# A change to a kernel

A Trainium2 kernel in Tile for eight cores. Each change is traced through the code before it is run; then its result is given, and at the end why.

## The inputs

From the reference program:

~~~python
kernel_name = 'mk_conv_preact_d2_conv_nchw128_c6f1c3'
~~~

The reference program's inputs, by name, type and shape, before any split over the cores:

~~~text
x: bfloat16 [104, 128, 16, 16]
L0_conv_w_in: bfloat16 [384, 128]
L0_conv_b_in: bfloat16 [384]
L0_conv_w_out: bfloat16 [128, 128]
L0_conv_b_out: bfloat16 [128]
L1_conv_w_down: bfloat16 [128, 128, 9]
L1_conv_w_up: bfloat16 [128, 128, 9]
L1_conv_w_right: bfloat16 [128, 128, 9]
L1_conv_w_left: bfloat16 [128, 128, 9]
~~~

## The kernel

This version passes the check below.

~~~python
import math
import concourse.bass as bass
import concourse.tile as tile
from concourse import mybir
from concourse.kernels.custom_comms.operand import get_peer_info
from concourse.libnrt import PhysicalAddress, logical_to_physical_core_id
AF = mybir.ActivationFunctionType
ALU = mybir.AluOpType
F32 = mybir.dt.float32
BF16 = mybir.dt.bfloat16
PSUM = bass.MemoryType.PSUM
ET = mybir.EngineType
NH = 4
DH = 32
L = 256
NT = 21
NO = 13
SHIFT = 82.0
RING = lambda i, j: 2 + 8 * i + j % 8
NODES0 = (
    [RING(0, j) for j in range(4)]
    + [RING(1, j) for j in range(4)]
    + [RING(2, j) for j in range(4)]
    + [0]
    + [RING(0, 4), RING(0, 7), 1, RING(1, 4), RING(1, 7), RING(2, 4), RING(2, 7), RING(2, 6)]
)
def mirror(n):
    if n < 2:
        return 1 - n
    i, j = divmod(n - 2, 8)
    return RING(2 - i, j + 4)
NODES1 = [mirror(n) for n in NODES0]
def neighbours(n):
    if n == 0:
        return [RING(2, j) for j in (0, 2, 4, 6)]
    if n == 1:
        return [RING(0, j) for j in (0, 2, 4, 6)]
    i, j = divmod(n - 2, 8)
    out = [RING(i, j - 1), RING(i, j + 1)]
    if i > 0:
        out.append(RING(i - 1, j))
    if i < 2:
        out.append(RING(i + 1, j))
    if j % 2 == 0 and i == 0:
        out.append(1)
    if j % 2 == 0 and i == 2:
        out.append(0)
    return out
EDGES = [[NODES0.index(m) for m in neighbours(NODES0[t])] for t in range(NO)]
for _t in range(NO):
    assert sorted(NODES1[s] for s in EDGES[_t]) == sorted(neighbours(NODES1[_t]))
GROUPS = [(0, 4), (4, 5), (9, 4)]
BLOCKS = [(0, 4), (4, 4), (13, 3), (16, 2), (8, 5), (18, 3)]
ORDER = [1, 2, 0, 3] + list(range(4, NO))
RANK = {i: k for k, (b, n) in enumerate(BLOCKS) for i in range(b, b + n)}
def input_shard_spec():
    return {"x": (("core_a", "core_b"), None, None, None)}
def runs(first, count):
    out = []
    k = first
    while k < first + count:
        n = 1
        while (
            k + n < first + count
            and NODES0[k + n] == NODES0[k] + n
            and NODES1[k + n] == NODES1[k] + n
        ):
            n += 1
        out.append((k, n, NODES0[k], NODES1[k]))
        k += n
    return out
def physical(logical, arm):
    return PhysicalAddress.from_phys(logical_to_physical_core_id(logical, arm.node_id_4), node_id=arm.node_id_4)
def dma_mask(logical, arm):
    return get_peer_info(physical(logical, arm), physical(logical - logical % 8, arm)).peer_dma_mask
def kernel(tc, ins, outs):
    nc = tc.nc
    x, out = ins["x"], outs[0]
    pid = nc.sync.partition_id()
    half = pid % 2
    with (
        tc.tile_pool(name="const", bufs=1) as cp,
        tc.tile_pool(name="work", bufs=2) as wp,
        tc.tile_pool(name="psum", bufs=1, space=PSUM) as pp,
    ):
        X = cp.tile([128, NT, L], BF16, name="X")
        for b0, bn in BLOCKS:
            for k, n, n0, n1 in runs(b0, bn):
                off = n0 + half * (n1 - n0)
                nc.sync.dma_start(
                    out=X[:, k : k + n, :],
                    in_=x[bass.ds(off, n)].rearrange("n c h w -> c n (h w)"),
                )
        w_in = cp.tile([128, 3, 128], BF16, name="w_in")
        nc.scalar.dma_start(out=w_in[:], in_=ins["L0_conv_w_in"][:, :].rearrange("(g o) c -> o g c", g=3))
        b_in = cp.tile([128, 3, 1], BF16, name="b_in")
        nc.scalar.dma_start(out=b_in[:], in_=ins["L0_conv_b_in"][:].rearrange("(g o u) -> o g u", g=3, u=1))
        w_o = cp.tile([128, 128], BF16, name="w_o")
        nc.gpsimd.dma_start(out=w_o[:], in_=ins["L0_conv_w_out"][:, :])
        b_o = cp.tile([128, 1], BF16, name="b_o")
        nc.gpsimd.dma_start(out=b_o[:], in_=ins["L0_conv_b_out"][:].rearrange("(o u) -> o u", u=1))
        wc = cp.tile([128, 4, 128, 9], BF16, name="wc")
        gmat = cp.tile([128, 32, 4], F32, name="gmat")
        nc.gpsimd.memset(gmat[:], 0.25)
        nc.gpsimd.affine_select(
            out=gmat[:], in_=gmat[:], compare_op=ALU.is_ge, fill=0.0, base=0,
            pattern=[[-4, 32], [0, 4]], channel_multiplier=1,
        )
        nc.gpsimd.affine_select(
            out=gmat[:], in_=gmat[:], compare_op=ALU.is_ge, fill=0.0, base=3,
            pattern=[[4, 32], [0, 4]], channel_multiplier=-1,
        )
        ident = cp.tile([128, 128], BF16, name="ident")
        nc.gpsimd.memset(ident[:], 0.0)
        nc.gpsimd.affine_select(
            out=ident[:], in_=ident[:], compare_op=ALU.not_equal, fill=1.0, base=0,
            pattern=[[-1, 128]], channel_multiplier=1,
        )
        mhalf = cp.tile([128, 5], F32, name="mhalf")
        nc.gpsimd.memset(mhalf[:], -0.5)
        V = cp.tile([128, NT, 2, NH, DH + 1], BF16, name="V")
        nc.gpsimd.memset(V[:, :, :, :, DH : DH + 1], 1.0)
        for p, k in enumerate(("L1_conv_w_down", "L1_conv_w_up", "L1_conv_w_right", "L1_conv_w_left")):
            nc.gpsimd.dma_start(out=wc[:, p], in_=ins[k][:, :, :])
        bq = cp.tile([128, 1], F32, name="bq")
        nc.vector.tensor_copy(bq[:], b_in[:, 0])
        def bank(shape, name, dt=F32, tag="C"):
            return pp.tile(shape, dt, name=name, tag=tag)
        def two_banks(shape, name, dt=F32):
            return pp.tile(shape, dt, name=name, tag="S", bufs=3)
        wt = cp.tile([128, 4, 128], BF16, name="wt")
        ps = two_banks([128, 3, 128], "ps_w", BF16)
        for g in range(3):
            nc.tensor.transpose(ps[:, g], w_in[:, g], ident[:])
        nc.scalar.copy(wt[:, 0:3], ps[:])
        wqT, wkT, wvT, woT = (wt[:, g] for g in range(4))
        bo = cp.tile([128, 1], F32, name="bo")
        def output_weights():
            po = bank([128, 128], "ps_wo", BF16)
            nc.tensor.transpose(po[:], w_o[:], ident[:])
            nc.vector.tensor_copy(wt[:, 3], po[:])
            psb = bank([128, 1], "ps_b")
            nc.tensor.matmul(psb[:], lhsT=woT, rhs=b_in[:, 2], start=True, stop=True)
            nc.vector.tensor_tensor(bo[:], psb[:], b_o[:], op=ALU.add)
        def norm_coeffs(st, n, tag):
            sq = wp.tile([128, n], F32, name="sq_" + tag, tag="sq", bufs=3)
            nc.vector.tensor_tensor(sq[:], st[:, :, 0], st[:, :, 0], op=ALU.mult)
            nc.vector.tensor_tensor(st[:, :, 1], sq[:], st[:, :, 1], op=ALU.add)
            gp = bank([128, n, 2], "gp_" + tag)
            nc.tensor.matmul(gp[:], lhsT=gmat[:].rearrange("p a b -> p (a b)"), rhs=st, start=True, stop=True)
            gm = wp.tile([128, n, 2], F32, name="gm_" + tag, tag="gm", bufs=3)
            nc.vector.tensor_copy(gm[:], gp[:])
            var = wp.tile([128, n], F32, name="var_" + tag, tag="var", bufs=3)
            nc.vector.tensor_tensor(var[:], gm[:, :, 0], gm[:, :, 0], op=ALU.mult)
            nc.vector.scalar_tensor_tensor(
                var[:], in0=gm[:, :, 1], scalar=1e-5, in1=var[:], op0=ALU.add, op1=ALU.subtract
            )
            nc.vector.tensor_scalar(var[:], var[:], 1e-5, None, op0=ALU.max)
            sc = wp.tile([128, n], F32, name="sc_" + tag, tag="sc", bufs=3)
            nc.gpsimd.tensor_tensor(sc[:], var[:], mhalf[:, :n], op=ALU.pow)
            sh = wp.tile([128, n], F32, name="sh_" + tag, tag="sh", bufs=3)
            nc.vector.scalar_tensor_tensor(sh[:], in0=gm[:, :, 0], scalar=-1.0, in1=sc[:], op0=ALU.mult, op1=ALU.mult)
            return sc, sh
        xn = cp.tile([128, NT, L], BF16, name="xn")
        kT = cp.tile([128, NT, L], BF16, name="kT")
        qT = cp.tile([128, NO, L], BF16, name="qT")
        def block_norm(bi):
            b0, bn = BLOCKS[bi]
            st = wp.tile([128, bn, 2], F32, name="st%d" % bi, tag="st", bufs=3)
            for i in range(bn):
                s6 = wp.tile([128, 6], F32, name="s6", tag="s6", bufs=4)
                nc.vector.bn_stats(s6[:], X[:, b0 + i, :])
                nc.vector.bn_aggr(st[:, i], s6[:])
            sc, sh = norm_coeffs(st[:], bn, "b%d" % bi)
            for i in range(bn):
                nc.vector.tensor_scalar(
                    xn[:, b0 + i, :], X[:, b0 + i, :], sc[:, i : i + 1], sh[:, i : i + 1],
                    op0=ALU.mult, op1=ALU.add,
                )
        def project(a, cn, early=False):
            new = two_banks if early else bank
            pk = new([128, cn, L], "pk")
            for u in range(0, cn, 2):
                w = min(2, cn - u)
                nc.tensor.matmul(pk[:, u : u + w], lhsT=wkT, rhs=xn[:, a + u : a + u + w], start=True, stop=True)
            if early:
                nc.scalar.copy(kT[:, a : a + cn], pk[:])
            else:
                nc.vector.tensor_copy(kT[:, a : a + cn], pk[:])
            if a < NO:
                pq = new([128, cn, L], "pq")
                for u in range(0, cn, 2):
                    w = min(2, cn - u)
                    nc.tensor.matmul(pq[:, u : u + w], lhsT=wqT, rhs=xn[:, a + u : a + u + w], start=True, stop=True)
                nc.vector.tensor_scalar(qT[:, a : a + cn], pq[:], bq[:], None, op0=ALU.add)
            pv = new([128, 2 * cn, 128], "pv")
            for u in range(2 * cn):
                nc.tensor.matmul(
                    pv[:, u], lhsT=xn[:, a + u // 2, (u % 2) * 128 : (u % 2) * 128 + 128], rhs=wvT,
                    start=True, stop=True,
                )
            nc.vector.tensor_copy(
                V[:, a : a + cn].rearrange("p n c h d -> p (n c) h d")[:, :, :, 0:DH],
                pv[:].rearrange("p u (h d) -> p u h d", h=NH),
            )
        def block(bi):
            b0, bn = BLOCKS[bi]
            block_norm(bi)
            step = 4 if bi == 0 else 2
            for c0 in range(0, bn, step):
                project(b0 + c0, min(step, bn - c0), early=bi == 0)
        x1 = cp.tile([128, NO, L], BF16, name="x1")
        st2 = cp.tile([128, NO, 2], F32, name="st2")
        rz = cp.tile([128, NO, 2, NH, 1], F32, name="rz")
        inv = 1.0 / math.sqrt(DH)
        exps = []
        def scores(t, s):
            S = [two_banks([128, 2, 2, L], "S") for _ in range(2)]
            for ch in range(2):
                for h in range(NH):
                    r = slice(32 * h, 32 * h + 32)
                    m = nc.tensor.matmul(
                        S[h // 2][:, h % 2, ch], lhsT=kT[r, s, ch * 128 : ch * 128 + 128], rhs=qT[r, t, :],
                        start=True, stop=True,
                    )
            return S
        def attend(t):
            O = pp.tile([128, 2, NH, DH + 1], F32, name="O", tag="O")
            edges = sorted(EDGES[t], key=lambda s: RANK[s])
            first = True
            for s in edges:
                S = scores(t, s)
                for hp in range(2):
                    P = wp.tile([128, 2, 2, L], BF16, name="P", tag="P", bufs=6)
                    nc.scalar.activation(P[:], S[hp][:], AF.Exp, scale=inv, bias=-SHIFT)
                    for ch in range(2):
                        for h in range(2):
                            for qc in range(2):
                                nc.tensor.matmul(
                                    O[:, qc, 2 * hp + h, :],
                                    lhsT=P[:, h, ch, qc * 128 : qc * 128 + 128],
                                    rhs=V[:, s, ch, 2 * hp + h, :],
                                    start=first, stop=s == edges[-1] and ch == 1, skip_group_check=True,
                                )
                                first = False
            nc.vector.reciprocal(rz[:, t], O[:, :, :, DH : DH + 1])
            A = wp.tile([128, 2, NH, DH], BF16, name="A", tag="A")
            nc.vector.tensor_tensor(A[:], O[:, :, :, 0:DH], rz[:, t].to_broadcast([128, 2, NH, DH]), op=ALU.mult)
            pt = bank([128, 2, 128], "pt", BF16, tag="O")
            for qc in range(2):
                nc.tensor.transpose(pt[:, qc], A[:, qc].rearrange("p h d -> p (h d)"), ident[:])
            AT = wp.tile([128, L], BF16, name="AT", tag="AT")
            nc.vector.tensor_copy(AT[:], pt[:].rearrange("p a b -> p (a b)"))
            po = bank([128, L], "po", tag="O")
            nc.tensor.matmul(po[:], lhsT=woT, rhs=AT[:], start=True, stop=True)
            nc.vector.scalar_tensor_tensor(x1[:, t], in0=po[:], scalar=bo[:], in1=X[:, t], op0=ALU.add, op1=ALU.add)
            s6 = wp.tile([128, 6], F32, name="s6b", tag="s6", bufs=4)
            nc.vector.bn_stats(s6[:], x1[:, t])
            nc.vector.bn_aggr(st2[:, t], s6[:])
        wcT = cp.tile([128, 4, 9, 128], BF16, name="wcT")
        def conv_weights(p):
            for k0, kn in ((0, 5), (5, 4)):
                pw = bank([128, kn, 128], "pw", BF16)
                for k in range(kn):
                    nc.tensor.transpose(pw[:, k], wc[:, p, :, k0 + k], ident[:])
                nc.vector.tensor_copy(wcT[:, p, k0 : k0 + kn], pw[:])
        Y = [cp.tile([128, 16, n, 16], BF16, name="Y%d" % g) for g, (_, n) in enumerate(GROUPS)]
        Y2 = [cp.tile([128, 16, n, 16], BF16, name="Y2%d" % g) for g, (_, n) in enumerate(GROUPS)]
        R = [cp.tile([128, n, 16, 16], BF16, name="R%d" % g) for g, (_, n) in enumerate(GROUPS)]
        TAPS = [4, 3, 5, 2, 6, 1, 7, 0, 8]
        def normalize2(g):
            a, n = GROUPS[g]
            sc, sh = norm_coeffs(st2[:, a : a + n], n, "g%d" % g)
            for i in range(n):
                nc.vector.tensor_scalar(
                    Y[g][:, :, i, :], x1[:, a + i].rearrange("p (h w) -> p h w", h=16),
                    sc[:, i : i + 1], sh[:, i : i + 1], op0=ALU.mult, op1=ALU.add,
                )
        def step(new, g, p, prev, cur, dst):
            n = GROUPS[g][1]
            pc = new([128, n, 16], "pc")
            for i, k in enumerate(TAPS):
                d = k - 4
                lo, hi = max(0, -d), min(16, 16 - d)
                nc.tensor.matmul(
                    pc[:, :, lo:hi], lhsT=wcT[:, p, k], rhs=prev[:, :, lo + d : hi + d],
                    start=i == 0, stop=i == 8,
                )
            nc.vector.scalar_tensor_tensor(dst, in0=pc[:], scalar=0.0, in1=cur, op0=ALU.max, op1=ALU.add)
        def conv_step(g, k, new=bank):
            y, y2 = Y[g], Y2[g]
            p, i = k // 15, k % 15 + 1
            r = 15 - i
            if p == 0:
                step(new, g, 0, y[:, i - 1], y[:, i], y[:, i])
            elif p == 1:
                step(new, g, 1, y[:, r + 1], y[:, r], y[:, r])
            elif p == 2:
                if i == 1:
                    nc.vector.tensor_copy(y2[:, 0], y[:, :, :, 0].rearrange("p h n -> p n h"))
                step(new, g, 2, y2[:, i - 1], y[:, :, :, i].rearrange("p h n -> p n h"), y2[:, i])
            else:
                step(new, g, 3, y2[:, r + 1], y2[:, r], y2[:, r])
                if r == 8:
                    residual(nc.gpsimd, g, 8, 8)
                elif r == 4:
                    residual(nc.gpsimd, g, 4, 4)
                elif r == 0:
                    residual(nc.vector, g, 0, 4)
        def residual(eng, g, w0, wn):
            a, n = GROUPS[g]
            eng.tensor_tensor(
                R[g][:, :, :, w0 : w0 + wn],
                x1[:, a : a + n].rearrange("p n (h w) -> p n h w", h=16)[:, :, :, w0 : w0 + wn],
                Y2[g][:, w0 : w0 + wn, :, :].rearrange("p w n h -> p n h w"),
                op=ALU.add,
            )
        block(0)
        block(1)
        block(2)
        output_weights()
        attend(1)
        attend(2)
        block(3)
        attend(0)
        block(4)
        attend(3)
        block(5)
        for p in range(4):
            conv_weights(p)
        normalize2(0)
        for t in range(4, 9):
            attend(t)
        for t in range(9, 13):
            attend(t)
        EARLY = 12
        for k in range(60):
            conv_step(0, k)
        normalize2(1)
        for k in range(EARLY):
            conv_step(1, k)
        normalize2(2)
        for k in range(60):
            if k + EARLY < 60:
                conv_step(1, k + EARLY, two_banks)
            conv_step(2, k, two_banks)
        def store(g, r, src):
            a, n = GROUPS[g]
            for k, m, n0, n1 in runs(a, n):
                o = 26 * (r // 2) + (n0 if r % 2 == 0 else n1)
                nc.sync.dma_start(
                    out=out[o : o + m].rearrange("n c h w -> c n (h w)"), in_=src[:, k - a : k - a + m, :]
                )
        G = [cp.tile([128, 8, n * L], BF16, name="G%d" % g) for g, (_, n) in enumerate(GROUPS)]
        with tc.collective(replica_groups=[list(range(8))], shared_outs=[t[:] for t in G], sems=3) as cc:
            for g, (a, n) in enumerate(GROUPS):
                recv = cc.sems[g]
                for arm in tc.SwitchCoreId([ET.Pool], n=128):
                    rank = arm.logical % 8
                    if rank == 0:
                        masks = [dma_mask(arm.logical + r, arm) for r in range(1, 8)]
                        cc.wait_entry_barrier(synchronizes=[G[g][:]])
                        cc.wait_inc(recv, sum(bin(m).count("1") for m in masks), acquire=[G[g][:]])
                        continue
                    to = physical(arm.logical - rank, arm)
                    cc.remote_dma(
                        G[g][:, rank], R[g][:].rearrange("p n h w -> p (n h w)"),
                        remote_sem=recv, pid=to.pnc, routing_id=to.rid, dma_engine_mask=dma_mask(arm.logical, arm),
                    )
        for g, (a, n) in enumerate(GROUPS):
            store(g, 0, R[g][:].rearrange("p n h w -> p n (h w)"))
        with tc.If(pid == 0):
            for g, (a, n) in enumerate(GROUPS):
                for r in range(1, 8):
                    store(g, r, G[g][:, r].rearrange("p (n l) -> p n l", n=n))
~~~

## The check

Each version is built for the chip and then run in the instruction-level simulator with its race detector on. The run must end, and the outputs must be finite and agree with the reference within bounds. A version can fail by a data race, a semaphore race, a deadlock, NaN or inf, wrong values, a read of memory that it has not written, or a refusal by the build. The simulator fills memory that was never written with NaN and refuses most reads of bytes that still belong to an earlier tile. Tile gives a tile its slot at its first write; tiles of one tag take their slots in the order in which the code first writes them, while other ready work may be reordered; a deadlock over slots is found when the kernel is built.

## Change 1, to the kernel above

~~~diff
--- before.py
+++ after.py
@@ -50,7 +50,7 @@
 for _t in range(NO):
     assert sorted(NODES1[s] for s in EDGES[_t]) == sorted(neighbours(NODES1[_t]))
 GROUPS = [(0, 4), (4, 5), (9, 4)]
-BLOCKS = [(0, 4), (4, 4), (13, 3), (16, 2), (8, 5), (18, 3)]
+BLOCKS = [(0, 2), (2, 2), (4, 4), (13, 3), (16, 2), (8, 5), (18, 3)]
 ORDER = [1, 2, 0, 3] + list(range(4, NO))
 RANK = {i: k for k, (b, n) in enumerate(BLOCKS) for i in range(b, b + n)}
 def input_shard_spec():
@@ -177,38 +177,28 @@
                     xn[:, b0 + i, :], X[:, b0 + i, :], sc[:, i : i + 1], sh[:, i : i + 1],
                     op0=ALU.mult, op1=ALU.add,
                 )
-        def project(a, cn, early=False):
-            new = two_banks if early else bank
-            pk = new([128, cn, L], "pk")
-            for u in range(0, cn, 2):
-                w = min(2, cn - u)
-                nc.tensor.matmul(pk[:, u : u + w], lhsT=wkT, rhs=xn[:, a + u : a + u + w], start=True, stop=True)
-            if early:
-                nc.scalar.copy(kT[:, a : a + cn], pk[:])
+        def project(kind, a, cn, new=None):
+            p = (new or bank)([128, cn * L], "p" + kind)
+            if kind == "v":
+                p = p[:].rearrange("p (u c) -> p u c", c=128)
+                for u in range(2 * cn):
+                    nc.tensor.matmul(
+                        p[:, u], lhsT=xn[:, a + u // 2, (u % 2) * 128 : (u % 2) * 128 + 128], rhs=wvT,
+                        start=True, stop=True,
+                    )
+                nc.vector.tensor_copy(
+                    V[:, a : a + cn].rearrange("p n c h d -> p (n c) h d")[:, :, :, 0:DH],
+                    p.rearrange("p u (h d) -> p u h d", h=NH),
+                )
+                return
+            w, dst = (wkT, kT) if kind == "k" else (wqT, qT)
+            nc.tensor.matmul(p[:], lhsT=w, rhs=xn[:, a : a + cn], start=True, stop=True)
+            if kind == "k" and new:
+                nc.scalar.copy(dst[:, a : a + cn], p[:])
+            elif kind == "k":
+                nc.vector.tensor_copy(dst[:, a : a + cn], p[:])
             else:
-                nc.vector.tensor_copy(kT[:, a : a + cn], pk[:])
-            if a < NO:
-                pq = new([128, cn, L], "pq")
-                for u in range(0, cn, 2):
-                    w = min(2, cn - u)
-                    nc.tensor.matmul(pq[:, u : u + w], lhsT=wqT, rhs=xn[:, a + u : a + u + w], start=True, stop=True)
-                nc.vector.tensor_scalar(qT[:, a : a + cn], pq[:], bq[:], None, op0=ALU.add)
-            pv = new([128, 2 * cn, 128], "pv")
-            for u in range(2 * cn):
-                nc.tensor.matmul(
-                    pv[:, u], lhsT=xn[:, a + u // 2, (u % 2) * 128 : (u % 2) * 128 + 128], rhs=wvT,
-                    start=True, stop=True,
-                )
-            nc.vector.tensor_copy(
-                V[:, a : a + cn].rearrange("p n c h d -> p (n c) h d")[:, :, :, 0:DH],
-                pv[:].rearrange("p u (h d) -> p u h d", h=NH),
-            )
-        def block(bi):
-            b0, bn = BLOCKS[bi]
-            block_norm(bi)
-            step = 4 if bi == 0 else 2
-            for c0 in range(0, bn, step):
-                project(b0 + c0, min(step, bn - c0), early=bi == 0)
+                nc.vector.tensor_scalar(dst[:, a : a + cn], p[:], bq[:], None, op0=ALU.add)
         x1 = cp.tile([128, NO, L], BF16, name="x1")
         st2 = cp.tile([128, NO, 2], F32, name="st2")
         rz = cp.tile([128, NO, 2, NH, 1], F32, name="rz")
@@ -224,33 +214,33 @@
                         start=True, stop=True,
                     )
             return S
-        def attend(t):
-            O = pp.tile([128, 2, NH, DH + 1], F32, name="O", tag="O")
-            edges = sorted(EDGES[t], key=lambda s: RANK[s])
-            first = True
-            for s in edges:
-                S = scores(t, s)
-                for hp in range(2):
-                    P = wp.tile([128, 2, 2, L], BF16, name="P", tag="P", bufs=6)
-                    nc.scalar.activation(P[:], S[hp][:], AF.Exp, scale=inv, bias=-SHIFT)
-                    for ch in range(2):
-                        for h in range(2):
-                            for qc in range(2):
-                                nc.tensor.matmul(
-                                    O[:, qc, 2 * hp + h, :],
-                                    lhsT=P[:, h, ch, qc * 128 : qc * 128 + 128],
-                                    rhs=V[:, s, ch, 2 * hp + h, :],
-                                    start=first, stop=s == edges[-1] and ch == 1, skip_group_check=True,
-                                )
-                                first = False
+        def exp(S):
+            P = wp.tile([128, 2, 2, L], BF16, name="P", tag="P", bufs=6)
+            nc.scalar.activation(P[:], S[:], AF.Exp, scale=inv, bias=-SHIFT)
+            return P
+        def weigh(O, P, s, hp, first, last):
+            for ch in range(2):
+                for h in range(2):
+                    for qc in range(2):
+                        nc.tensor.matmul(
+                            O[:, qc, 2 * hp + h, :],
+                            lhsT=P[:, h, ch, qc * 128 : qc * 128 + 128],
+                            rhs=V[:, s, ch, 2 * hp + h, :],
+                            start=first and ch + h + qc == 0, stop=last and ch == 1, skip_group_check=True,
+                        )
+        def divide(t, O):
             nc.vector.reciprocal(rz[:, t], O[:, :, :, DH : DH + 1])
             A = wp.tile([128, 2, NH, DH], BF16, name="A", tag="A")
             nc.vector.tensor_tensor(A[:], O[:, :, :, 0:DH], rz[:, t].to_broadcast([128, 2, NH, DH]), op=ALU.mult)
+            return A
+        def flip(A):
             pt = bank([128, 2, 128], "pt", BF16, tag="O")
             for qc in range(2):
                 nc.tensor.transpose(pt[:, qc], A[:, qc].rearrange("p h d -> p (h d)"), ident[:])
             AT = wp.tile([128, L], BF16, name="AT", tag="AT")
             nc.vector.tensor_copy(AT[:], pt[:].rearrange("p a b -> p (a b)"))
+            return AT
+        def output(t, AT):
             po = bank([128, L], "po", tag="O")
             nc.tensor.matmul(po[:], lhsT=woT, rhs=AT[:], start=True, stop=True)
             nc.vector.scalar_tensor_tensor(x1[:, t], in0=po[:], scalar=bo[:], in1=X[:, t], op0=ALU.add, op1=ALU.add)
@@ -258,12 +248,11 @@
             nc.vector.bn_stats(s6[:], x1[:, t])
             nc.vector.bn_aggr(st2[:, t], s6[:])
         wcT = cp.tile([128, 4, 9, 128], BF16, name="wcT")
-        def conv_weights(p):
-            for k0, kn in ((0, 5), (5, 4)):
-                pw = bank([128, kn, 128], "pw", BF16)
-                for k in range(kn):
-                    nc.tensor.transpose(pw[:, k], wc[:, p, :, k0 + k], ident[:])
-                nc.vector.tensor_copy(wcT[:, p, k0 : k0 + kn], pw[:])
+        def conv_weights(p, k0, kn):
+            pw = bank([128, kn, 128], "pw", BF16)
+            for k in range(kn):
+                nc.tensor.transpose(pw[:, k], wc[:, p, :, k0 + k], ident[:])
+            nc.vector.tensor_copy(wcT[:, p, k0 : k0 + kn], pw[:])
         Y = [cp.tile([128, 16, n, 16], BF16, name="Y%d" % g) for g, (_, n) in enumerate(GROUPS)]
         Y2 = [cp.tile([128, 16, n, 16], BF16, name="Y2%d" % g) for g, (_, n) in enumerate(GROUPS)]
         R = [cp.tile([128, n, 16, 16], BF16, name="R%d" % g) for g, (_, n) in enumerate(GROUPS)]
@@ -315,35 +304,206 @@
                 Y2[g][:, w0 : w0 + wn, :, :].rearrange("p w n h -> p n h w"),
                 op=ALU.add,
             )
-        block(0)
-        block(1)
-        block(2)
-        output_weights()
-        attend(1)
-        attend(2)
-        block(3)
-        attend(0)
-        block(4)
-        attend(3)
-        block(5)
-        for p in range(4):
-            conv_weights(p)
-        normalize2(0)
-        for t in range(4, 9):
-            attend(t)
-        for t in range(9, 13):
-            attend(t)
-        EARLY = 12
-        for k in range(60):
-            conv_step(0, k)
-        normalize2(1)
-        for k in range(EARLY):
-            conv_step(1, k)
-        normalize2(2)
-        for k in range(60):
-            if k + EARLY < 60:
-                conv_step(1, k + EARLY, two_banks)
-            conv_step(2, k, two_banks)
+        edges = [(t, s) for t in ORDER for s in sorted(EDGES[t], key=lambda s: RANK[s])]
+        NE = len(edges)
+        def program():
+            HOP = 65
+            TAIL = 158 + HOP
+            DTAIL = 92 + HOP
+            pe = act = dve = 0.0
+            c_free = o_free = 0.0
+            conv_bank = {}
+            exp_end = {}
+            units = {}
+            usable = {}
+            def on_dve(at, ns):
+                nonlocal dve
+                dve = max(dve, at) + ns
+                return dve
+            block_norm(0)
+            block_norm(1)
+            for b in (0, 1):
+                a, n = BLOCKS[b]
+                project("k", a, n, two_banks)
+                project("q", a, n, two_banks)
+                project("v", a, n, two_banks)
+                for i in range(a, a + n):
+                    for kind in "kqv":
+                        usable[kind, i] = 0.0
+            block_norm(2)
+            setup = []
+            def norm(bi):
+                def run():
+                    block_norm(bi)
+                    b0, bn = BLOCKS[bi]
+                    t = on_dve(pe, 600 * bn + 700) + 1300
+                    for i in range(b0, b0 + bn):
+                        usable["x", i] = t
+                    return 60
+                setup.append((None, run))
+            def proj(kinds, a, n):
+                for kind in kinds:
+                    def run(kind=kind):
+                        nonlocal c_free
+                        project(kind, a, n)
+                        ns = 120 * n if kind == "v" else 70 * n
+                        c_free = on_dve(pe + ns + TAIL, 70 + 270 * n) + HOP
+                        for i in range(a, a + n):
+                            usable[kind, i] = c_free + 92
+                        return ns
+                    setup.append((("x", a), run))
+            def weights(p, k0, kn):
+                def run():
+                    nonlocal c_free
+                    conv_weights(p, k0, kn)
+                    c_free = on_dve(pe + 56 * kn + TAIL, 70 + 134 * kn) + HOP
+                    return 56 * kn
+                setup.append((None, run))
+            def wout():
+                nonlocal c_free
+                output_weights()
+                c_free = on_dve(pe + 500, 300) + HOP
+                return 500
+            for i in range(4, 8):
+                usable["x", i] = 0.0
+            proj("kv", 4, 2)
+            proj("kv", 6, 2)
+            norm(3)
+            proj("kv", 13, 2)
+            proj("kv", 15, 1)
+            setup.append((None, wout))
+            norm(4)
+            norm(5)
+            proj("q", 4, 2)
+            proj("q", 6, 2)
+            proj("kv", 16, 2)
+            proj("kv", 8, 2)
+            norm(6)
+            proj("kv", 10, 2)
+            proj("kv", 12, 1)
+            for p in range(4):
+                weights(p, 0, 5)
+                weights(p, 5, 4)
+            proj("q", 8, 2)
+            proj("q", 10, 2)
+            proj("q", 12, 1)
+            proj("kv", 18, 2)
+            proj("kv", 20, 1)
+            nb = 0
+            nav = 0
+            O = A = AT = None
+            o_at = 0.0
+            finishing = None
+            chains = {}
+            x1_at = {}
+            normed = set()
+            done = set()
+            def conv_ns(g):
+                n = GROUPS[g][1]
+                return 9 * max(25.5, n * 13.8 / 1.95 + 2.5)
+            while len(done) < len(GROUPS):
+                options = []
+                tb = deadline = 1e12
+                if nb < NE:
+                    t, s = edges[nb]
+                    ok = ("k", s) in usable and ("q", t) in usable
+                    if ok:
+                        need = [usable["k", s], usable["q", t]] + [exp_end.get(2 * nb - k, 0.0) + HOP for k in (2, 3)]
+                        tb = max(need)
+                        deadline = act - TAIL - 480
+                        def burst():
+                            nonlocal nb, act
+                            S = scores(*edges[nb])
+                            for u in range(2):
+                                act = max(act, pe + 480 + TAIL) + 904
+                                exp_end[2 * nb + u] = act
+                                units[2 * nb + u] = exp(S[u])
+                            nb += 1
+                            return 480
+                        options.append((tb, 0, 480, burst))
+                if nav < 2 * nb and finishing is None:
+                    t, s = edges[nav // 2]
+                    if ("v", s) in usable:
+                        first = nav == 0 or (nav % 2 == 0 and edges[nav // 2 - 1][0] != t)
+                        last = nav % 2 == 1 and (nav // 2 + 1 == NE or edges[nav // 2 + 1][0] != t)
+                        at = max(exp_end[nav] + HOP, usable["v", s], o_free if first else 0.0)
+                        def weighing(first=first, last=last, t=t, s=s):
+                            nonlocal nav, O, A, o_at, finishing
+                            if first:
+                                O = pp.tile([128, 2, NH, DH + 1], F32, name="O", tag="O")
+                            weigh(O, units.pop(nav), s, nav % 2, first, last)
+                            nav += 1
+                            if last:
+                                A = divide(t, O)
+                                on_dve(pe + 224 + TAIL, 75)
+                                o_at = on_dve(dve + 92, 340) + DTAIL
+                                finishing = ("flip", t)
+                            return 224
+                        options.append((at, 2, 224, weighing))
+                if finishing and finishing[0] == "flip":
+                    def flipping():
+                        nonlocal AT, o_at, finishing
+                        AT = flip(A)
+                        o_at = on_dve(pe + 112 + TAIL, 340) + DTAIL
+                        finishing = ("output", finishing[1])
+                        return 112
+                    options.append((o_at, 1, 112, flipping))
+                elif finishing:
+                    def outputting():
+                        nonlocal o_free, finishing
+                        t = finishing[1]
+                        output(t, AT)
+                        o_free = on_dve(pe + 131 + TAIL, 400) + HOP
+                        x1_at[t] = on_dve(dve + 92, 335) + 92 + 75 + 92
+                        finishing = None
+                        return 131
+                    options.append((o_at, 1, 131, outputting))
+                if setup:
+                    need, run = setup[0]
+                    if need is None or need in usable:
+                        options.append((max(c_free, usable[need] if need else 0.0), 3, 250, lambda: setup.pop(0)[1]()))
+                for g, (a, n) in enumerate(GROUPS):
+                    if g not in normed and all(t in x1_at for t in range(a, a + n)) and not setup and (g == 0 or g - 1 in normed):
+                        def gn(g=g, a=a, n=n):
+                            nonlocal c_free
+                            normed.add(g)
+                            normalize2(g)
+                            c_free = on_dve(pe + 300, 80) + HOP
+                            chains[g] = [0, on_dve(dve + 1900, 260 * n) + DTAIL]
+                            return 30
+                        options.append((max(c_free, max(x1_at[t] for t in range(a, a + n)) + 400), 1, 30, gn))
+                for g in list(chains):
+                    k, at = chains[g]
+                    over = nb == NE
+                    first_live = min(chains)
+                    bankat = conv_bank.get(g, 0.0) if over else c_free
+                    if not over and (g != first_live and False):
+                        continue
+                    def conv(g=g, over=over):
+                        nonlocal c_free
+                        k = chains[g][0]
+                        conv_step(g, k, two_banks if over else bank)
+                        ns = conv_ns(g)
+                        end = on_dve(pe + ns + TAIL, 70 + 17 * GROUPS[g][1])
+                        if not over:
+                            c_free = end + HOP
+                        chains[g] = [k + 1, end + DTAIL]
+                        if k == 59:
+                            del chains[g]
+                            done.add(g)
+                        return ns
+                    options.append((max(at, bankat), 4 + g, conv_ns(g), conv))
+                def allowed(o):
+                    return o[1] == 0 or max(pe, o[0]) + o[2] <= max(tb, deadline) + 20
+                fit = [o for o in options if allowed(o)]
+                if not fit:
+                    fit = [o for o in options if o[1] == 0]
+                start = min(max(pe, o[0]) for o in fit)
+                best = min((o for o in fit if max(pe, o[0]) <= start + 1), key=lambda o: o[1])
+                pe = max(pe, best[0])
+                pe += best[3]()
+        with tc.manual_schedule(engines={ET.PE}):
+            program()
         def store(g, r, src):
             a, n = GROUPS[g]
             for k, m, n0, n1 in runs(a, n):
~~~

### Trace

1. The hunks, in order.
- `BLOCKS`: the first block (0, 4) becomes (0, 2) and (2, 2), so block numbers shift by one and `RANK` changes.
- `project`: one kind (k, q or v) per call, a flat [128, cn*L] PSUM tile, tag C or S; `block` is removed.
- `attend` is split into `exp`, `weigh`, `divide`, `flip` and `output` (tags S, P, O, A, AT).
- `conv_weights` takes one chunk per call (tag C, then `wcT`).
- The fixed call list is replaced by `program()`, a greedy Python model that decides the trace order, run under `tc.manual_schedule(engines={ET.PE})`. `output_weights()` becomes a queued `setup` item.

2. PSUM space. S stays at 3 slots of 2*2*256*4 = 4096 B (6 banks), C is one bank and O is one bank: 8 banks. A flat tile with cn=2 is 512 fp32 = 2048 B, exactly one bank, and one matmul fills 512 columns, the limit the Trainium skill gives on its PSUM page. The total is unchanged.

3. Shapes in `project`. The output is [128, 512] against `rhs=xn[:, a : a + cn]` of [128, 2, 256], and `nc.scalar.copy(dst[:, a : a + cn], p[:])` mixes the same two shapes. Element counts agree and both walk in the same order. Whether the builder demands equal dimensions is not visible in the printed lines, so a small risk of refusal stays open.

4. Accumulation in `weigh`. `start=first and ch + h + qc == 0` fires once per O tile, as `first` did before. `first` is true when nav is even and the previous edge has another t. Later groups in the bank find clear bits and overwrite. The last unit sets stop. Closed.

5. Who writes `wt[:, 3]` and `bo`? Only `output_weights()`, through `nc.vector.tensor_copy(wt[:, 3], po[:])` and `nc.vector.tensor_tensor(bo[:], psb[:], b_o[:], op=ALU.add)`. The reader outside it is `output`: `lhsT=woT` and `scalar=bo[:]`. Formerly `output_weights()` stood before `attend(1)`. Now `setup.append((None, wout))` is the tenth item: k4, v4, k6, v6, norm(3), k13, v13, k15, v15, wout. The `outputting` option carries only `o_at`. Can it be chosen first?

6. Edges. t=1 is node RING(0,1), with sources 0, 2, 5. t=2 follows with 1, 3, 6, 15. Source 15 needs ("k", 15), the eighth setup item. The constants are TAIL = 223 and DTAIL = 157.

7. First trips of the loop.
- Burst 0: `tb` = 65; setup needs 0+250 <= 85 and is refused. The burst runs at 65, pe = 545, exp_end = 1672 and 2576.
- Limit is now 1873+20 = 1893. k4 runs at 545: dve 1518, c_free 1583. v4 runs at 1583 (1833 <= 1893): dve 2656, c_free 2721, pe 1823.
- Burst 1 at 1823: exp_end 3480 and 4384, pe 2303, limit 3701.
- weigh 0 at 2303, weigh 1 at 2641, k6 at 2865 (dve 3838, c_free 3903, pe 3005). v6 would end at 4153 and is refused.
- Burst 2 (edge (1,5), k5 usable at 1675) at 3545: exp_end 5288 and 6192, pe 4025, limit 5509.

8. Middle trips.
- weigh 2 at 4025, v6 at 4249 (dve 5322, c_free 5387), weigh 3 at 4489, pe 4713. norm(3) at 5387+250 exceeds 5509.
- Burst 3 (edge (2,1)) at 5353: exp_end 7096 and 8000, pe 5833, limit 7317.
- weigh 4 at 5833, then norm(3) at 6057: dve = 6057+2500 = 8557, and ("x", 13) is usable at 9857. pe 6117.
- weigh 5 at 6257 is the last of t=1: dve goes to 8632, then 9064, so o_at = 9221 and `finishing = ("flip", 1)`.
- Burst 4 at 7161 gives exp_end 8904 and 9808. Limit is 9125, so the flip at 9221 is refused.
- Burst 5 (edge (2,6)) at 8969: pe 9449, nb = 6.

9. The deciding trips. Edge 6 is (2,15); ("k", 15) is absent from `usable`, so there is no burst option and `tb` = 1e12 admits everything.
- Flip at 9449: dve 10124, o_at = 10281, `finishing = ("output", 1)`, pe 9561.
- k13 at 9857: dve 10830, c_free = 10895, pe 9997.
- Remaining options: output at 10281 and v13 at 10895. The minimum start is 10281, so `output(1, AT)` is traced now.
- v13, k15, v15 and wout are still in `setup`. Three further items must precede wout, each gated by c_free, so the order is not a near tie.

10. Can the schedule repair this? Dependencies come from access history in trace order: the read of `wt[:, 3]` precedes its write, so the later write is ordered after the read. PE is in manual order as well, and the transpose of `w_o` sits behind this matmul. `wt[:, 0:3]` had been written, so the tile exists, but its fourth quarter has never been written. `bo` has no write at all at that point, hence not even a slot when it is read. The model is plain Python arithmetic, so the same order arises on every build.

11. P slots, as a second place: burst n needs exp(2n-2), which needs weigh(2n-8) through the six P slots. At burst 5, nav = 6 and 2n-8 = 2, so it is clear there. Later trips are not followed, since the read in step 9 comes first.

12. Remaining places. `conv_step` with `bank` before all bursts end and `two_banks` afterwards uses known tags, and `conv_weights` is queued before any `normalize2`, which demands `not setup`. No such guard protects `output`.

13. Weighing. The certain fault is `output(1)` traced ahead of `output_weights()`: it reads `wt[:, 3]` and `bo` before any write. The shape mixing of step 3 is only possible, though earlier. If the read were let through, NaN would spread into `x1` for t=1. The forecast is a read of never-written memory.

Verdict before the run: it reads memory that it has not written, or goes out of bounds (chance of passing: 4 in 100).

### Result

The version deadlocked.

~~~text
concourse.bass_interp.DeadlockException: Deadlock detected!
Tile P_688 (needed by I-689, InstActivation from kernel.py::219) is waiting for a slot of tag 'P' (without tag= or offset=, a tile's tag is its name) of pool 'work' (bufs=6); all of that tag's slots are held by P_564, P_566, P_660, P_662, P_674, P_676.
Tile S_696 (needed by I-699, InstMatmult from kernel.py::212) is waiting for a slot of tag 'S' (without tag= or offset=, a tile's tag is its name) of pool 'psum' (bufs=3); all of that tag's slots are held by S_678, S_679, S_695.
If the tiles on a line above must be live at the same time, raise bufs= for their tag or give some of them another tag.
Core 0, ins I-691, InstActivation from kernel.py::219 deadlocked waiting for instruction I-689, InstActivation from kernel.py::219 to start in instruction I-691
Core 0, ins I-700, InstMatmult from kernel.py::212 deadlocked waiting for instruction I-699, InstMatmult from kernel.py::212 to start in instruction I-700
Core 0, ins I-701, InstMatmult from kernel.py::212 deadlocked waiting for instruction I-700, InstMatmult from kernel.py::212 to start in instruction I-701
Core 0, ins I-704, InstMatmult from kernel.py::212 deadlocked waiting for instruction I-703, InstMatmult from kernels/tile
~~~

## Trying a fix

P_688 is unit 20, the first exp of burst 10; S_696 is the second score tile of burst 11. The message is cut after I-703. Continuing steps 7 to 9, `q` for 4 raises `dve` to 22071, so the flip of t=2 waits until 22735 with nav 14. Bursts 8, 9, 10, `q` for 6 and burst 11 are traced meanwhile. The six P slots hold units 14 to 19. PE stands at I-699, which needs exp 20, which needs weigh 14, behind I-699 in PE's manual order. The `if nb < NE:` test omits step 11's condition. Burst n needs nav >= 2n-7. The same slip is in `over`: three conv tiles in S need nav >= 2*NE-6. Step 9's early `output` is a separate fault, still present, and needs `wout` traced first.

~~~diff
--- before.py
+++ after.py
@@ -364,4 +364,5 @@
                 output_weights()
                 c_free = on_dve(pe + 500, 300) + HOP
+                usable["wo"] = c_free + 92
                 return 500
             for i in range(4, 8):
@@ -405,5 +406,5 @@
                 options = []
                 tb = deadline = 1e12
-                if nb < NE:
+                if nb < NE and nav >= 2 * nb - 7:
                     t, s = edges[nb]
                     ok = ("k", s) in usable and ("q", t) in usable
@@ -449,5 +450,5 @@
                         return 112
                     options.append((o_at, 1, 112, flipping))
-                elif finishing:
+                elif finishing and "wo" in usable:
                     def outputting():
                         nonlocal o_free, finishing
@@ -458,5 +459,5 @@
                         finishing = None
                         return 131
-                    options.append((o_at, 1, 131, outputting))
+                    options.append((max(o_at, usable["wo"]), 1, 131, outputting))
                 if setup:
                     need, run = setup[0]
@@ -475,5 +476,5 @@
                 for g in list(chains):
                     k, at = chains[g]
-                    over = nb == NE
+                    over = nb == NE and nav >= 2 * NE - 6
                     first_live = min(chains)
                     bankat = conv_bank.get(g, 0.0) if over else c_free
~~~

Every burst now follows the weighing that frees its P slot, conv steps take S tiles only once the last exps can finish, and `output` follows both writes it reads. The loop cannot run dry: a refused burst leaves a weighing, a flip, an output or a setup item, and setup items only need earlier ones. No space is added. The remaining risk is a later fault hidden behind the deadlock, such as a race or a shape rule. Chance of passing: 85 in 100.

The patched version passed the check.

The run confirms that the patched order builds and computes right values; it was not run on a chip. No hunk was tested alone, so neither the `over` condition nor the `"wo"` guard is proven needed. The patch cures the fault. It holds back the bursts that run too far ahead and every `output` before `wout`, and keeps conv steps from taking S tiles too early. The forecast's "the weighing that frees its P slot" is inexact: the guard ensures weigh 2n-8, which frees the slot for exp 2n-2; burst n's own first exp needs weigh 2n-6.

## Why change 1 failed

The deciding rule comes from the message: a tile of a full tag waits for a slot, and PE's manual order cannot bring the releasing matmul forward. Before the change, `attend` wrote each edge's weighing right after its scores. The second rule is the check's: memory must be written before it is read. It was protected by `output_weights()` standing before `attend(1)`; no run reported its breach.

On a chip. The build stops while the instructions are being ordered, so no program exists and nothing reaches a chip.

The trace in hindsight. Step 11 had the right formula, that burst n needs "weigh(2n-8)", but tested only burst 5 and stopped: "Later trips are not followed". Step 12 looked only at the tag names and did not count when conv steps may take S tiles. Running the printed model past `wout` at 14657 through the two norms shows the breach at n = 11.

Steps 11 and 13 assumed that the unwritten read is met first. The check says that a deadlock over slots is found when the kernel is built, so a run-time read ranks behind it. Step 10's dependency claim about `wt[:, 3]` and `bo` is not shown by any run.

The arithmetic of steps 7 to 9 holds on recount: `output(1, AT)` is traced at 10281, before `output_weights()`. The patched version guards it with `"wo" in usable`. The shape doubt of step 3 drew no refusal in the patched version, which keeps those lines.

To carry over. When a generated order lets producers run ahead on an engine with manual order, count live tiles per tag against `bufs` at each trip, especially while a long estimate blocks the consumer. Rank a slot cycle found at build ahead of any run-time read.
